# Layer-norm applies rebalanced: attention's XN write split over two steps, and the experts' final normalise moved from GpSimd to the Vector engine

A Trainium2 kernel in raw Bass, reviewed for correctness before it was run.

## The reference

~~~python
import numpy as np
import jax
import jax.numpy as jnp
def _softmax(x, axis=-1):
    return jax.nn.softmax(x, axis=axis)
def _gelu(x):
    return jax.nn.gelu(x, approximate=True)
def _silu(x):
    return jax.nn.silu(x)
def _sigmoid(x):
    return jax.nn.sigmoid(x)
def _layernorm(x, axis=-1, eps=1e-05):
    m = jnp.mean(x, axis=axis, keepdims=True)
    v = jnp.var(x, axis=axis, keepdims=True)
    return (x - m) / jnp.sqrt(v + eps)
def _scatter_add(tgt, idx, src, axis=0):
    return tgt.at[idx].add(src)
def _segment_sum(src, seg, n):
    return jax.ops.segment_sum(src, seg, n)
kernel_name = 'mk_sandwich_d1_jaxref_r8_7c907a'
def setup_inputs(seed: int=0):
    np.random.seed(seed)
    _w = jnp.asarray
    def _L0_attn_setup():
        import jax, jax.numpy as jnp
        import numpy as np
        B, N, C = (32, 64, 128)
        H = 16
        D = C // H
        MAX_SEQ = 64
        BASE = 10000.0
        def _rope_tables(n, d):
            position = jnp.arange(n, dtype=jnp.float32)[:, None]
            div_term = jnp.exp(jnp.arange(0, d, 2, dtype=jnp.float32) * (-np.log(BASE) / d))
            ang = position * div_term
            return (jnp.sin(ang), jnp.cos(ang))
        def _apply_rope(x, sin, cos):
            x1 = x[..., ::2]
            x2 = x[..., 1::2]
            out = jnp.stack([x1 * cos - x2 * sin, x1 * sin + x2 * cos], axis=-1)
            return out.reshape(*x.shape[:-1], -1)
        key = jax.random.key(seed)
        k1, k2, k3, k4, k5 = jax.random.split(key, 5)
        s = 0.02
        return {'x': jax.random.normal(k1, (B, N, C), dtype=jnp.float32), 'w_qkv': jax.random.normal(k2, (3 * C, C), dtype=jnp.float32) * s, 'b_qkv': jax.random.normal(k3, (3 * C,), dtype=jnp.float32) * s, 'w_lepe': jax.random.normal(k4, (C, 1, 3), dtype=jnp.float32) * s, 'b_lepe': jax.random.normal(k5, (C,), dtype=jnp.float32) * s}
    _L0_attn_in = _L0_attn_setup()
    def _L0_ffn_setup():
        import jax, jax.numpy as jnp
        import numpy as np
        E = 8
        TOP_K = 2
        ROUTE_SCALE = 1.0
        ALPHA = 1.702
        LIMIT = 7.0
        D = 128
        F = 128
        B, S = (2, 128)
        def swiglu(h):
            g = jnp.minimum(h[..., ::2], LIMIT)
            l = jnp.clip(h[..., 1::2], -LIMIT, LIMIT)
            return g * jax.nn.sigmoid(ALPHA * g) * (l + 1.0)
        if __name__ == '__main__':
            out = reference(**setup_inputs())
            print(out.shape, out.dtype)
        key = jax.random.key(seed)
        ks = jax.random.split(key, 16)
        sd = 1.0 / np.sqrt(D)
        sf = 1.0 / np.sqrt(F)
        return {'x': jax.random.normal(ks[0], (B, S, D), jnp.float32), 'gate_w': jax.random.normal(ks[1], (E, D), jnp.float32) * sd, 'gate_b': jax.random.normal(ks[2], (E,), jnp.float32) * 0.01, 'w1': jax.random.normal(ks[3], (E, 2 * F, D), jnp.float32) * sd, 'b1': jax.random.normal(ks[4], (E, 2 * F), jnp.float32) * 0.01, 'w3': jax.random.normal(ks[5], (E, 2 * F, D), jnp.float32) * sd, 'b3': jax.random.normal(ks[6], (E, 2 * F), jnp.float32) * 0.01, 'w2': jax.random.normal(ks[7], (E, D, F), jnp.float32) * sf, 'b2': jax.random.normal(ks[8], (E, D), jnp.float32) * 0.01, 'sw1': jax.random.normal(ks[9], (2 * F, D), jnp.float32) * sd, 'sb1': jax.random.normal(ks[10], (2 * F,), jnp.float32) * 0.01, 'sw3': jax.random.normal(ks[11], (2 * F, D), jnp.float32) * sd, 'sb3': jax.random.normal(ks[12], (2 * F,), jnp.float32) * 0.01, 'sw2': jax.random.normal(ks[13], (D, F), jnp.float32) * sf, 'sb2': jax.random.normal(ks[14], (D,), jnp.float32) * 0.01}
    _L0_ffn_in = _L0_ffn_setup()
    _d = {'L0_attn_x': _L0_attn_in['x'], 'L0_attn_w_qkv': _L0_attn_in['w_qkv'], 'L0_attn_b_qkv': _L0_attn_in['b_qkv'], 'L0_attn_w_lepe': _L0_attn_in['w_lepe'], 'L0_attn_b_lepe': _L0_attn_in['b_lepe'], 'L0_ffn_gate_w': _L0_ffn_in['gate_w'], 'L0_ffn_gate_b': _L0_ffn_in['gate_b'], 'L0_ffn_w1': _L0_ffn_in['w1'], 'L0_ffn_b1': _L0_ffn_in['b1'], 'L0_ffn_w3': _L0_ffn_in['w3'], 'L0_ffn_b3': _L0_ffn_in['b3'], 'L0_ffn_w2': _L0_ffn_in['w2'], 'L0_ffn_b2': _L0_ffn_in['b2'], 'L0_ffn_sw1': _L0_ffn_in['sw1'], 'L0_ffn_sb1': _L0_ffn_in['sb1'], 'L0_ffn_sw3': _L0_ffn_in['sw3'], 'L0_ffn_sb3': _L0_ffn_in['sb3'], 'L0_ffn_sw2': _L0_ffn_in['sw2'], 'L0_ffn_sb2': _L0_ffn_in['sb2']}
    _x0 = _d['L0_attn_x']
    _d['L0_attn_x'] = jax.random.normal(jax.random.fold_in(jax.random.key(seed), 1), (16, 512, 128), dtype=_x0.dtype)
    del _x0
    return _d
def reference(L0_attn_x, L0_attn_w_qkv, L0_attn_b_qkv, L0_attn_w_lepe, L0_attn_b_lepe, L0_ffn_gate_w, L0_ffn_gate_b, L0_ffn_w1, L0_ffn_b1, L0_ffn_w3, L0_ffn_b3, L0_ffn_w2, L0_ffn_b2, L0_ffn_sw1, L0_ffn_sb1, L0_ffn_sw3, L0_ffn_sb3, L0_ffn_sw2, L0_ffn_sb2):
    def _L0_attn_ref(x, w_qkv, b_qkv, w_lepe, b_lepe):
        import jax, jax.numpy as jnp
        import numpy as np
        B, N, C = (32, 64, 128)
        H = 16
        D = C // H
        MAX_SEQ = 64
        BASE = 10000.0
        def _rope_tables(n, d):
            position = jnp.arange(n, dtype=jnp.float32)[:, None]
            div_term = jnp.exp(jnp.arange(0, d, 2, dtype=jnp.float32) * (-np.log(BASE) / d))
            ang = position * div_term
            return (jnp.sin(ang), jnp.cos(ang))
        def _apply_rope(x, sin, cos):
            x1 = x[..., ::2]
            x2 = x[..., 1::2]
            out = jnp.stack([x1 * cos - x2 * sin, x1 * sin + x2 * cos], axis=-1)
            return out.reshape(*x.shape[:-1], -1)
        b, n, c = x.shape
        scale = 1.0 / np.sqrt(D)
        sin, cos = _rope_tables(n, D)
        qkv = (x @ w_qkv.T + b_qkv).reshape(b, n, 3, H, D).transpose(2, 0, 3, 1, 4)
        q, k, v = (qkv[0], qkv[1], qkv[2])
        q = jax.nn.elu(q) + 1.0
        k = jax.nn.elu(k) + 1.0
        q = _apply_rope(q, sin, cos)
        k = _apply_rope(k, sin, cos)
        attn = jnp.einsum('bhnd,bhmd->bhnm', q, k) * scale
        attn = jax.nn.softmax(attn, axis=-1)
        attn_out = jnp.einsum('bhnm,bhmd->bhnd', attn, v)
        attn_out = attn_out.transpose(0, 2, 1, 3).reshape(b, n, c)
        v_conv = v.transpose(0, 2, 1, 3).reshape(b, n, c).transpose(0, 2, 1)
        lepe = jax.lax.conv_general_dilated(v_conv, w_lepe, window_strides=(1,), padding=((1, 1),), dimension_numbers=('NCH', 'OIH', 'NCH'), feature_group_count=c) + b_lepe[None, :, None]
        lepe = lepe.transpose(0, 2, 1)
        return attn_out + lepe
    def _L0_ffn_ref(x, gate_w, gate_b, w1, b1, w3, b3, w2, b2, sw1, sb1, sw3, sb3, sw2, sb2):
        import jax, jax.numpy as jnp
        import numpy as np
        E = 8
        TOP_K = 2
        ROUTE_SCALE = 1.0
        ALPHA = 1.702
        LIMIT = 7.0
        D = 128
        F = 128
        B, S = (2, 128)
        def swiglu(h):
            g = jnp.minimum(h[..., ::2], LIMIT)
            l = jnp.clip(h[..., 1::2], -LIMIT, LIMIT)
            return g * jax.nn.sigmoid(ALPHA * g) * (l + 1.0)
        if __name__ == '__main__':
            out = reference(**setup_inputs())
            print(out.shape, out.dtype)
        inp_shape = x.shape
        xt = x.reshape(-1, D)
        logits = xt @ gate_w.T
        scores = jax.nn.softmax(logits.astype(jnp.float32), axis=-1)
        biased = scores + gate_b.astype(jnp.float32)
        idx = jax.lax.top_k(biased, TOP_K)[1]
        weights = (jnp.take_along_axis(scores, idx, axis=-1) * ROUTE_SCALE).astype(x.dtype)
        cw = jnp.sum(jax.nn.one_hot(idx, E, dtype=x.dtype) * weights[..., None], axis=1)
        h1 = jnp.einsum('td,efd->etf', xt, w1) + b1[:, None, :]
        h3 = jnp.einsum('td,efd->etf', xt, w3) + b3[:, None, :]
        a = swiglu(h1 * h3)
        y = jnp.einsum('etf,edf->etd', a, w2) + b2[:, None, :]
        routed = jnp.einsum('te,etd->td', cw, y)
        sh = swiglu((xt @ sw1.T + sb1) * (xt @ sw3.T + sb3))
        shared = sh @ sw2.T + sb2
        return (routed + shared).reshape(inp_shape)
    x = L0_attn_x
    x = x + _layernorm(_L0_attn_ref(_layernorm(x, axis=-1), L0_attn_w_qkv, L0_attn_b_qkv, L0_attn_w_lepe, L0_attn_b_lepe), axis=-1)
    x = x + _layernorm(_L0_ffn_ref(_layernorm(x, axis=-1), L0_ffn_gate_w, L0_ffn_gate_b, L0_ffn_w1, L0_ffn_b1, L0_ffn_w3, L0_ffn_b3, L0_ffn_w2, L0_ffn_b2, L0_ffn_sw1, L0_ffn_sb1, L0_ffn_sw3, L0_ffn_sb3, L0_ffn_sw2, L0_ffn_sb2), axis=-1)
    return x
_drawn_inputs = setup_inputs
def setup_inputs(seed=0):
    import zlib
    import numpy as np
    out = dict(_drawn_inputs(seed))
    spreads = {}
    factors = {'L0_ffn_b1': 8.0,
     'L0_ffn_b3': 8.0,
     'L0_ffn_b2': 22.67,
     'L0_ffn_sb1': 8.0,
     'L0_ffn_sb3': 8.0,
     'L0_ffn_sb2': 8.0}
    for name, (base, spread) in spreads.items():
        noise = np.random.default_rng([zlib.crc32(name.encode()), seed]).standard_normal(out[name].shape)
        drawn = base * np.exp(spread * noise) if base else spread * noise
        out[name] = jnp.asarray(drawn.astype(out[name].dtype))
    for name, factor in factors.items():
        out[name] = (out[name] * factor).astype(out[name].dtype)
    return out
~~~

## The kernel before

This version passed the check below.

Parts that the change does not touch are left out, as marked.

~~~python
import concourse.bass as bass
from concourse import mybir
from contextlib import ExitStack
F32 = mybir.dt.float32
F32R = mybir.dt.float32r
BF16 = mybir.dt.bfloat16
I32 = mybir.dt.int32
U32 = mybir.dt.uint32
U16 = mybir.dt.uint16
ALU = mybir.AluOpType
ACT = mybir.ActivationFunctionType
AX = mybir.AxisListType
P = 128
B, N, C = 16, 512, 128
H, D = 16, 8
QC = N // P
NE, TOPK, F = 8, 2, 128
EXP_ALL = NE + 1
WEIGHTS = 9
BIAS_LOW = 32
ALPHA, LIMIT, EPS = 1.702, 7.0, 1e-5
SCALE = 1.0 / (D ** 0.5)
PARTS = 3
ROWS_QK = PARTS * PARTS * D
ROWS_ALL = ROWS_QK + PARTS
QPARTS = 2 * PARTS - 1
HALF = H // 2
HG = 4
VW = 32
FIRST = 3
ST_BANKS, S_BANKS = 2, 3
TILES = H * QC
SLOTS = H
# ... lines 34 to 54 left out
def attention(nc, x_in, wqkvT, chan, ones, rope_cos, rope_sin, perm, ident, X, IDF, BD, load_weights):
    nc.disable_value_cache = True
    es = ExitStack()
    with es:
        def sb(name, shape, dt):
            return es.enter_context(nc.sbuf_tensor(name, shape, dt))
        def sem(name):
            return es.enter_context(nc.semaphore(name))
        WQKV = sb("WQKV", [P, 3 * C], F32)
        PERM = sb("PERM", [P, P], F32)
        IDB = sb("IDB", [P, P], BF16)
        CHAN = sb("CHAN", [P, 7], F32)
        BP1 = sb("BP1", [P, 2], F32)
        COS = sb("COS", [P, N], F32)
        SIN = sb("SIN", [P, N], F32)
        NHALF = sb("NHALF", [P, QC], F32)
# ... lines 71 to 74 left out
        XN = sb("XN", [P, QC, C], F32)
# ... lines 76 to 80 left out
        Y = sb("Y", [P, 2, QC, C], F32)
        Z = sb("Z", [P, QC, C], F32)
        REC = sb("REC", [P, QC, HG], F32)
        MX = sb("MX", [P, QC, H], F32)
        MP = sb("MP", [P, 2, QC, PARTS, HALF], BF16)
        MR = sb("MR", [P, 2, QC, HALF], F32)
        XT = sb("XT", [P, 2, N], F32)
        EXQ = sb("EXQ", [P, 2, N], F32)
        EL = sb("EL", [P, 2, N], F32)
        ROT = sb("ROT", [P, 2, N], F32)
        RES = sb("RES", [P, 2, N], F32)
        PT = sb("PT", [P, 2, PARTS, N], BF16)
        VT = sb("VT", [P, N + 2], F32)
        TAP = sb("TAP", [P, N], F32)
        LP = sb("LP", [P, 2, N], F32)
        MT = sb("MT", [PARTS * HALF, 2, N], BF16)
        QS = [sb(f"QS{i}", [P, H, N], BF16) for i in range(2)]
        KS = [sb(f"KS{i}", [P, H, N], BF16) for i in range(2)]
        V = [sb(f"V{i}", [P, QC, H, VW], F32) for i in range(2)]
        PR = sb("PR", [P, 2, HG, N], F32)
        OT = sb("OT", [P, 2, N], F32)
        psST = [es.enter_context(nc.psum_tensor(f"psST{i}", [P, N], F32)) for i in range(ST_BANKS)]
        psS = [es.enter_context(nc.psum_tensor(f"psS{i}", [P, N], F32)) for i in range(S_BANKS)]
        psPV = es.enter_context(nc.psum_tensor("psPV", [P, N], F32))
        psM = [es.enter_context(nc.psum_tensor(f"psM{i}", [P, N], F32)) for i in range(2)]
        SCR = [nc.dram_tensor(f"scratch_parts{w}", [2, H, QPARTS, D, N], BF16, kind="Internal").ap() for w in range(2)]
        SCM = nc.dram_tensor("scratch_max", [2, 2, PARTS * HALF, N], BF16, kind="Internal").ap()
# ... lines 108 to 148 left out
        NCONST = 8
        LOADS = 3 * 16 * 2
        MISC = ["xT", "q", "k", "mT1", "O3", "Rq", "Rk", "O0", "lepeT", "mT0", "O1", "vT", "V", "O2"]
        def misc_bank(use):
            return psM[MISC.index(use) % 2]
        READER = {"xT": (2, xT_ready, 1, 1), "mT1": (0, mT_ready, 2, 2), "q": (2, qk_elu[0], 1, 1),
# ... lines 155 to 232 left out
        def _(pe):
# ... lines 234 to 272 left out
            def misc(t, s):
                nxt, prep, prev = t + 1, t + 2, t + (-1)
                if s == 0 and prep.live:
                    misc_freed(pe, t, "xT")
                    pe.wait_ge(xn_ready, prep.done(1, 1))
                    m = misc_bank("xT")
                    for qc in range(QC):
                        last = nc.tensor.transpose(m[:, qc * P:(qc + 1) * P], XN[:, qc, :], IDF[:])
                    last.then_inc(xT_psum, 1)
                if s == 3 and t.live:
                    misc_freed(pe, t, "mT1")
# ... lines 284 to 358 left out
        def _(act):
# ... lines 360 to 364 left out
            def extra(t, s):
# ... lines 366 to 373 left out
                if s == 0 and prep.live:
                    act.wait_ge(xT_psum, prep.done(1, 1))
                    if due(before := (prep + (-2)).done(1, 1)):
                        act.wait_ge(vT_psum, before)
# ... lines 378 to 436 left out
        def _(dve):
            nc.vector.memset(VT[:], 0.0).then_inc(lead, 1)
            dve.wait_ge(consts, 16 * NCONST)
            nc.vector.tensor_copy(IDB[:], IDF[:])
            nc.vector.tensor_scalar(BP1[:], CHAN[:, 0:2], 1.0, None, ALU.add).then_inc(lead, 1)
            dve.wait_ge(lead, 2)
            dve.wait_ge(ones_set, 1)
            def elu(b, w, step):
# ... lines 445 to 453 left out
                nc.vector.scalar_tensor_tensor(out=EL[:, w, :], in0=misc_bank("qk"[w])[:], scalar=BP1[:, w:w + 1],
                                               in1=EXQ[:, w, :], op0=ALU.add, op1=ALU.max).then_inc(qk_elu[w], 1)
            def normalise(b, g, use):
                m = misc_bank(use)[:].rearrange("p (q j v) -> p q j v", q=QC, j=HG)
                dve.wait_ge(oT_psum, b.done(4, g + 1))
# ... lines 459 to 462 left out
                if g == 0:
                    if due(before := b.done(1, -1)):
                        dve.wait_ge(z_ready, before)
                y = Y[:, b.par, :, g * HG * D:(g + 1) * HG * D].rearrange("p q (j d) -> p q j d", j=HG)
                nc.vector.tensor_tensor(y, m[:, :, :, 0:D], REC[:].unsqueeze(3).to_broadcast([P, QC, HG, D]),
                                        ALU.mult).then_inc(o_norm, 1)
            def extra(t, s, j):
                nxt, prep, prev, far = t + 1, t + 2, t + (-1), t + 3
# ... lines 471 to 474 left out
                if s in (6, 7) and j == 0 and prep.live:
# ... lines 476 to 479 left out
                    nc.vector.tensor_tensor(RES[:, w, :], misc_bank(("Rq", "Rk")[w])[:], SIN[:],
                                            ALU.mult).then_inc(rot_sin[w], 1)
                if s == 8 and j == 1 and t.live:
                    normalise(t, 0, "O0")
                if s == 9 and j == 1 and prev.live:
                    dve.wait_ge(lepeT_psum, prev.done(1, 1))
                    dve.wait_ge(o_norm, prev.done(4, 4))
                    nc.vector.tensor_tensor(Y[:, prev.par], misc_bank("lepeT")[:].rearrange("p (q c) -> p q c", q=QC),
                                            Y[:, prev.par],
                                            ALU.add).then_inc(y_ready, 1)
                if s == 11 and j == 1 and t.live:
                    normalise(t, 1, "O1")
                if s == 14 and j == 1 and nxt.live:
                    dve.wait_ge(v_psum, nxt.done(1, 1))
# ... lines 494 to 497 left out
                if s == 15 and j == 1 and t.live:
                    normalise(t, 2, "O2")
                if s == 10 and j == 1 and prev.live:
                    dve.wait_ge(y_ready, prev.done(1, 1))
# ... lines 502 to 504 left out
                if s == 11 and j == 3 and prev.live:
                    dve.wait_ge(stats1, prev.done(1, 1))
                    if due(before := prev.done(1, 0)):
                        dve.wait_ge(z_ready, before)
                    dve.sem_inc(passed, 1)
                    for qc in range(QC):
                        last = nc.vector.bn_aggr(MV1[:, qc, :], ST1[:, qc, :])
                    last.then_inc(aggr1, 1)
                if s == 1 and j == 1 and far.live:
                    dve.wait_ge(x_loaded[far.par], far.done_par(16))
                    for qc in range(QC):
                        last = nc.vector.bn_stats(ST0[:, qc, :], X[:, far.number() * QC + qc, :])
                    last.then_inc(stats0, 1)
                if s == 3 and j == 2 and far.live:
                    dve.wait_ge(stats0, far.done(1, 1))
                    dve.sem_inc(passed, 1)
                    for qc in range(QC):
                        last = nc.vector.bn_aggr(MV0[:, qc, :], ST0[:, qc, :])
                    last.then_inc(aggr0, 1)
                if s == 13 and j == 2 and far.live:
                    dve.wait_ge(rstd0, far.done(1, 1))
                    if due(before := far.done(1, 0)):
                        dve.wait_ge(xT_psum, before)
                    for qc in range(QC):
                        last = nc.vector.tensor_scalar(XN[:, qc, :], X[:, far.number() * QC + qc, :], MV0[:, qc, 0:1],
                                                       RS0[:, qc:qc + 1], ALU.subtract, ALU.mult)
                    last.then_inc(xn_ready, 1)
            def iteration(t):
                nxt = t + 1
                for s in range(SLOTS):
                    for j in range(HG):
                        if nxt.live:
                            k = 4 * s + j
                            dve.wait_ge(s_psum, nxt.done(64, k + 1))
                            if s % HALF == 0 and j == 0:
                                if due(before := nxt.done(5, 0)):
                                    dve.wait_ge(mx_step[s // HALF], before)
                            nc.vector.tensor_reduce(out=MX[:, j, s:s + 1], in_=bank(psS, k)[:], axis=AX.X,
                                                    op=ALU.max).then_inc(s_max, 1)
                        extra(t, s, j)
            everywhere(iteration)(dve)
        @block.gpsimd
        def _(pool):
            nc.gpsimd.memset(NHALF[:], -0.5).then_inc(half_set, 1)
            nc.gpsimd.memset(BD[:], 0.0)
# ... lines 550 to 559 left out
            def split_max(b, hf):
# ... lines 561 to 567 left out
                step = mx_step[hf]
                nc.gpsimd.tensor_scalar(n[0], m, -1.0, 0.0, ALU.mult, ALU.add).then_inc(step, 1)
                pool.wait_ge(step, b.done(5, 1))
                nc.gpsimd.tensor_tensor(r, m, n[0], ALU.add).then_inc(step, 1)
                pool.wait_ge(step, b.done(5, 2))
                pool.sem_inc(passed, 1)
                nc.gpsimd.tensor_scalar(n[1], r, -1.0, 0.0, ALU.mult, ALU.add).then_inc(step, 1)
                pool.wait_ge(step, b.done(5, 3))
                nc.gpsimd.tensor_tensor(r, r, n[1], ALU.add).then_inc(step, 1)
                pool.wait_ge(step, b.done(5, 4))
                pool.sem_inc(passed, 1)
                nc.gpsimd.tensor_scalar(n[2], r, -1.0, 0.0, ALU.mult, ALU.add).then_inc(step, 1)
            def rsqrt(b, MV, VE, RS, aggr, eps, rstd, free):
                pool.wait_ge(aggr, b.done(1, 1))
                pool.sem_inc(passed, 1)
                nc.gpsimd.tensor_scalar(VE[:], MV[:, :, 1], 1.0, EPS, ALU.mult, ALU.add).then_inc(eps, 1)
                pool.wait_ge(eps, b.done(1, 1))
                if due(before := b.done(1, 0)):
                    pool.wait_ge(free, before)
                nc.gpsimd.tensor_tensor(RS[:], VE[:], NHALF[:], ALU.pow).then_inc(rstd, 1)
            def lepe(b):
                pool.wait_ge(lepe_mid, b.done(1, 1))
                for tap, (first, w) in enumerate(((0, 3), (2, 5))):
# ... lines 591 to 593 left out
                    nc.gpsimd.tensor_scalar(TAP[:], VT[:, first:first + N], CHAN[:, w:w + 1], 0.0, ALU.mult,
                                            ALU.add).then_inc(tap_ready, 1)
                    pool.wait_ge(tap_ready, b.done(2, tap + 1))
                    nc.gpsimd.tensor_tensor(LP[:, b.par, :], LP[:, b.par, :], TAP[:], ALU.add).then_inc(tap_added, 1)
            def iteration(t):
                nxt, prep, prev, far = t + 1, t + 2, t + (-1), t + 3
# ... lines 600 to 605 left out
                if prep.live:
                    for w in range(2):
                        pool.wait_ge(qk_elu[w], prep.done(1, 1))
                        if due(before := prep.done(1, 0)):
                            pool.wait_ge(resid[w], before)
                        nc.gpsimd.tensor_tensor(ROT[:, w, :], EL[:, w, :], COS[:], ALU.mult).then_inc(rot_cos[w], 1)
                    for w in range(2):
                        pool.wait_ge(rot_cos[w], prep.done(1, 1))
                        pool.wait_ge(rot_sin[w], prep.done(1, 1))
                        nc.gpsimd.tensor_tensor(ROT[:, w, :], ROT[:, w, :], RES[:, w, :], ALU.add).then_inc(rot_sum[w], 1)
                if nxt.live:
                    split_max(nxt, 0)
                for w in range(2):
                    if prep.live:
                        pool.wait_ge(part1[w], prep.done(1, 1))
                        nc.gpsimd.tensor_tensor(RES[:, w, :], ROT[:, w, :], PT[:, w, 0, :], ALU.subtract).then_inc(resid[w], 1)
                if prep.live:
                    for w in range(2):
                        pool.wait_ge(part2[w], prep.done(1, 1))
                        nc.gpsimd.tensor_tensor(PT[:, w, 2, :], RES[:, w, :], PT[:, w, 1, :], ALU.subtract).then_inc(part3[w], 1)
                if prev.live:
                    rsqrt(prev, MV1, VE1, RS1, aggr1, eps1, rstd1, z_ready)
                    pool.wait_ge(rstd1, prev.done(1, 1))
                    nc.gpsimd.tensor_tensor(SH1[:], MV1[:, :, 0], RS1[:], ALU.mult).then_inc(shift1, 1)
                    pool.wait_ge(shift1, prev.done(2, 1))
                    pool.sem_inc(passed, 1)
                    nc.gpsimd.tensor_scalar(SH1[:], SH1[:], -1.0, 0.0, ALU.mult, ALU.add).then_inc(shift1, 1)
                    pool.wait_ge(shift1, prev.done(2, 2))
                    if due(before := prev.done(1, 0)):
                        pool.wait_ge(x1_ready, before)
                    pool.wait_ge(y_ready, prev.done(1, 1))
                    pool.sem_inc(passed, 1)
                    for qc in range(QC):
                        last = nc.gpsimd.tensor_scalar(Z[:, qc, :], Y[:, prev.par, qc, :], RS1[:, qc:qc + 1],
                                                       SH1[:, qc:qc + 1], ALU.mult, ALU.add)
                    last.then_inc(z_ready, 1)
                    pool.wait_ge(z_ready, prev.done(1, 1))
                    x = X[:, bass.ds(prev.number() * QC, QC), :]
                    nc.gpsimd.tensor_tensor(x, x, Z[:], ALU.add).then_inc(x1_ready, 1)
            everywhere(iteration)(pool)
def experts(nc, W1, W3, W2, GW, GB, BIAS, BD, weights, X, IDF, out):
    es = ExitStack()
    with es:
        def sb(name, shape, dt):
            return es.enter_context(nc.sbuf_tensor(name, shape, dt))
        def sem(name):
            return es.enter_context(nc.semaphore(name))
        LOW = BIAS_LOW
        LAG = 3
        HA_BUFS = 3
        WH = [sb(f"WH{m}", [P, EXP_ALL, 2, F], F32R) for m in range(2)]
        WL = [sb(f"WL{m}", [P, EXP_ALL, 2, F], F32R) for m in range(2)]
        GHL = sb("GHL", [P, 2, NE], F32R)
        LG = sb("LG", [P, QC, NE], F32)
        IOTA = sb("IOTA", [P, NE], F32)
        NHALF = sb("NHALFB", [P, QC], F32)
        ST2 = sb("ST2", [P, QC, 6], F32)
        MV2 = sb("MV2", [P, QC, 2], F32)
        VE2 = sb("VE2", [P, QC], F32)
        RS2 = sb("RS2", [P, QC], F32)
        ST3 = sb("ST3", [P, QC, 6], F32)
        MV3 = sb("MV3", [P, QC, 2], F32)
        VE3 = sb("VE3", [P, QC], F32)
        RS3 = sb("RS3", [P, QC], F32)
        SH3 = sb("SH3", [P, QC], F32)
        XN = sb("XNB", [P, QC, C], F32)
        XH = sb("XH", [P, 2, N], F32R)
        XL = sb("XL", [P, 2, N], F32R)
        GM = sb("GM", [P, QC, 1], F32)
        GE = sb("GE", [P, QC, NE], F32)
        GS = sb("GS", [P, QC, 1], F32)
        GR = sb("GR", [P, QC, 1], F32)
        SC = sb("SC", [P, QC, NE], F32)
        BI = sb("BI", [P, QC, NE], F32)
        TOP = sb("TOP", [P, QC, 8], F32)
        IDX = sb("IDX", [P, QC, 8], U32)
        IDXF = sb("IDXF", [P, QC, TOPK], F32)
        PICK = sb("PICK", [P, TOPK, QC, NE], F32)
        CW = sb("CW", [P, 2, QC, EXP_ALL], F32)
        CWX = sb("CWX", [P, 2, QC, LOW + EXP_ALL], F32R)
        CWT = sb("CWT", [LOW + EXP_ALL, 2, N], F32R)
        BX = sb("BX", [LOW + EXP_ALL, C], F32R)
        BHIGH = sb("BHIGH", [LOW + EXP_ALL, C], F32R)
        A1 = sb("A1", [P, 2, 2, N], F32)
        G = sb("G", [P, 2, N], F32)
        L = sb("L", [P, 2, N], F32)
        TH = sb("TH", [P, 2, N], F32)
        GT = sb("GT", [P, 2, N], F32)
        HA = sb("HA", [P, HA_BUFS, N], F32)
        YW = sb("YW", [P, 2, QC, C], F32)
        ACC = sb("ACC", [P, 2, QC, C], F32)
        Z = sb("ZB", [P, QC, C], F32)
        OUT = sb("OUT", [P, 2, QC, C], F32)
        RING = 6
        psH = [es.enter_context(nc.psum_tensor(f"psH{i}", [P, N], F32)) for i in range(RING)]
        psY = es.enter_context(nc.psum_tensor("psY", [P, N], F32))
        psX = es.enter_context(nc.psum_tensor("psX", [P, N], F32))
        ready = sem("gate_split")
        split = sem("weights_split")
        passed = sem("passedB")
        iota_done, wh_ready = sem("iota_done"), sem("weights_high")
        stats2, aggr2, eps2, rstd2, xn_ready = (sem(s) for s in ("stats2", "aggr2", "eps2", "rstd2", "xn2_ready"))
        stats3, aggr3, eps3, rstd3, z_ready = (sem(s) for s in ("stats3", "aggr3", "eps3", "rstd3", "z3_ready"))
        xT_psum, xh_ready, xl_ready = sem("xT2_psum"), sem("xh_ready"), sem("xl_ready")
        logits_psum, logits_read = sem("logits_psum"), sem("logits_read")
        gate_step = sem("gate_step")
        gate_exp = sem("gate_exp")
        biased = sem("biased")
        cwT_psum, cwT_ready = sem("cwT_psum"), sem("cwT_ready")
        h1_psum, h3_psum = sem("h1_psum"), sem("h3_psum")
        a1_ready, gl_ready = sem("a1_ready"), sem("gl_ready")
        g_clip, l_clip = sem("g_clipped"), sem("l_clipped")
        tanh_done, l_plus = sem("tanh_done"), sem("l_plus")
        gate_done, ha_ready = sem("gate_done"), sem("ha_ready")
        y_psum, y_read = sem("y_psum"), sem("y_read")
        summed = sem("summed")
        shift3, x2_ready = sem("shift3"), sem("x2_ready")
        stored = [sem(f"stored{i}") for i in range(2)]
        GATE_STEPS = 16
        SUMS = NE - 1
        SPLIT_BEFORE = ((1, 4), (3, 1), (4, 3), (5, 3))
        FIRST_SPLITS = len(SPLIT_BEFORE)
        def everywhere(emit):
            def loop(eng):
                for c in range(-1, FIRST):
                    emit(Batch(0, c))
                with eng.Fori(0, (B - 1 - FIRST) // 2) as i:
                    emit(Batch(i, FIRST))
                    emit(Batch(i, FIRST + 1))
                for c in (B - 1, B):
                    emit(Batch(0, c))
            return loop
        block = es.enter_context(nc.Block())
        @block.sync
        def _(sp):
            def iteration(t):
                b = t + (-1)
                if b.live:
                    sp.wait_ge(x2_ready, b.done(1, 1))
                    sp.dma_start(out[bass.ds(b.number() * QC, QC)].rearrange("q p c -> p q c"),
                                 OUT[:, b.par]).then_inc(stored[b.par], 16)
# ... lines 747 to 750 left out
        def _(pe):
# ... lines 752 to 781 left out
            def prepare(b, s):
                if s == 2:
                    pe.wait_ge(xn_ready, b.done(1, 1))
                    if due(before := b.done(1, 0)):
                        pe.wait_ge(cwT_ready, before)
                    for qc in range(QC):
                        last = nc.tensor.transpose(psX[:, qc * P:(qc + 1) * P], XN[:, qc, :], IDF[:])
                    last.then_inc(xT_psum, 1)
                if s == 4:
                    pe.wait_ge(xh_ready, b.done(1, 1))
# ... lines 792 to 822 left out
        def _(act):
# ... lines 824 to 826 left out
            def prepare(b, s):
                if s == 2:
                    act.wait_ge(xT_psum, b.done(1, 1))
                    if due(before := b.done(2 * EXP_ALL, -2 * EXP_ALL)):
                        act.wait_ge(h3_psum, before)
# ... lines 832 to 858 left out
            def weigh(b, e):
                act.wait_ge(y_psum, b.done(EXP_ALL, e + 1))
                if e == 0:
                    act.wait_ge(gate_step, b.done(GATE_STEPS, GATE_STEPS))
                    if due(before := b.done(1, -1)):
                        act.wait_ge(z_ready, before)
                else:
                    if due(before := b.done(SUMS, max(e - 2, 0))):
# ... lines 867 to 899 left out
        def _(dve):
# ... lines 901 to 907 left out
            nc.vector.tensor_tensor(BX[LOW:LOW + EXP_ALL], BD[LOW:LOW + EXP_ALL], BHIGH[LOW:LOW + EXP_ALL].bitcast(F32),
                                    ALU.subtract)
            nc.vector.tensor_tensor(GHL[:, 1], GW[:], GHL[:, 0].bitcast(F32), ALU.subtract).then_inc(ready, 1)
            def split_weights(e):
                dve.wait_ge(wh_ready, 2 + e)
                for m, W in enumerate((W1, W3)):
                    nc.vector.tensor_tensor(WL[m][:, e], W[:, e].rearrange("p (f g) -> p g f", g=2),
                                            WH[m][:, e].bitcast(F32), ALU.subtract)
                nc.vector.tensor_scalar(W2[:, e], W2[:, e], 0.5, None, ALU.mult).then_inc(split, 1)
            def prepare(b, s):
                def step(n):
# ... lines 919 to 929 left out
                if s == (1, 4):
                    dve.wait_ge(rstd2, b.done(1, 1))
                    for qc in range(QC):
                        last = nc.vector.tensor_scalar(XN[:, qc, :], X[:, b.number() * QC + qc, :], MV2[:, qc, 0:1],
                                                       RS2[:, qc:qc + 1], ALU.subtract, ALU.mult)
                    last.then_inc(xn_ready, 1)
                if s == (3, 1):
                    dve.wait_ge(xh_ready, b.done(1, 1))
                    nc.vector.tensor_tensor(XL[:, b.par, :], psX[:], XH[:, b.par, :].bitcast(F32),
                                            ALU.subtract).then_inc(xl_ready, 1)
                if s == (4, 2):
                    dve.wait_ge(logits_psum, b.done(1, 1))
                    nc.vector.tensor_reduce(out=LG[:], in_=psX[:, 0:QC * 2 * NE].rearrange("p (q a e) -> p q e a", q=QC, a=2),
                                            axis=AX.X, op=ALU.add).then_inc(gate_step, 1)
                if s == (4, 3):
                    step(1)
                    nc.vector.tensor_reduce(out=GM[:], in_=LG[:], axis=AX.X, op=ALU.max).then_inc(gate_step, 1)
                if s == (4, 4):
                    step(2)
                    nc.vector.tensor_tensor(GE[:], LG[:], GM[:].to_broadcast([P, QC, NE]), ALU.subtract).then_inc(gate_step, 1)
                if s == (5, 3):
                    dve.wait_ge(gate_exp, b.done(1, 1))
                    nc.vector.tensor_reduce(out=GS[:], in_=GE[:], axis=AX.X, op=ALU.add).then_inc(gate_step, 1)
                if s == (5, 4):
                    step(4)
                    nc.vector.reciprocal(GR[:], GS[:]).then_inc(gate_step, 1)
                if s == (6, 0):
                    step(5)
                    nc.vector.tensor_tensor(SC[:], GE[:], GR[:].to_broadcast([P, QC, NE]), ALU.mult).then_inc(gate_step, 1)
                if s == (6, 1):
                    step(6)
                    nc.vector.tensor_tensor(BI[:], SC[:], GB[:].unsqueeze(1).to_broadcast([P, QC, NE]),
                                            ALU.add).then_inc(gate_step, 1)
                if s == (6, 2):
                    dve.wait_ge(gate_step, b.done(GATE_STEPS, 7))
# ... lines 965 to 983 left out
                if s == (7, 1):
                    step(11)
                    nc.vector.tensor_tensor(PICK[:, 0], PICK[:, 0], PICK[:, 1], ALU.add).then_inc(gate_step, 1)
                if s == (7, 2):
                    step(12)
                    if due(before := b.done(EXP_ALL, -EXP_ALL)):
                        dve.wait_ge(y_read, before)
                    nc.vector.tensor_tensor(CW[:, b.par, :, 0:NE], PICK[:, 0], SC[:], ALU.mult).then_inc(gate_step, 1)
                if s == (7, 3):
                    step(13)
# ... lines 994 to 996 left out
                if s == (7, 4):
                    step(14)
                    nc.vector.tensor_tensor(CWX[:, b.par, :, EXP_ALL:2 * EXP_ALL], CW[:, b.par],
                                            CWX[:, b.par, :, 0:EXP_ALL].bitcast(F32), ALU.subtract).then_inc(gate_step, 1)
                if s == (7, 5):
                    nc.vector.tensor_copy(CWX[:, b.par, :, LOW:LOW + EXP_ALL], CW[:, b.par]).then_inc(gate_step, 1)
            def products(b, e, gl):
                T = (G, L)[gl]
# ... lines 1005 to 1009 left out
                nc.vector.scalar_tensor_tensor(out=T[:, (b.par + e) % 2, :], in0=psH[(4 * e + 2 * gl + 1) % RING][:],
                                               scalar=BIAS[:, 1, gl, e:e + 1], in1=A1[:, (b.par + e) % 2, gl, :],
                                               op0=ALU.add, op1=ALU.mult).then_inc(gl_ready, 1)
            def clip(b, e, gl):
                dve.wait_ge(gl_ready, b.done(2 * EXP_ALL, 2 * e + gl + 1))
# ... lines 1015 to 1020 left out
            def gated(b, e):
                dve.wait_ge(tanh_done, b.done(EXP_ALL, e + 1))
                if due(before := b.done(EXP_ALL, e - 1)):
                    dve.wait_ge(ha_ready, before)
                nc.vector.scalar_tensor_tensor(out=GT[:, (b.par + e) % 2, :], in0=TH[:, (b.par + e) % 2, :], scalar=1.0, in1=G[:, (b.par + e) % 2, :],
                                               op0=ALU.add, op1=ALU.mult).then_inc(gate_done, 1)
            def complete(b):
                dve.wait_ge(y_psum, b.done(EXP_ALL, EXP_ALL))
                dve.wait_ge(summed, b.done(SUMS, SUMS))
                nc.vector.tensor_tensor(ACC[:, b.par], psY[:].rearrange("p (q c) -> p q c", q=QC), ACC[:, b.par],
                                        ALU.add).then_inc(y_read, 1)
            def finish(b, s):
                if s == (2, 3):
                    dve.wait_ge(y_read, b.done(EXP_ALL, EXP_ALL))
                    for qc in range(QC):
                        last = nc.vector.bn_stats(ST3[:, qc, :], ACC[:, b.par, qc, :])
                    last.then_inc(stats3, 1)
                if s == (3, 0):
                    dve.wait_ge(stats3, b.done(1, 1))
                    if due(before := b.done(1, 0)):
                        dve.wait_ge(z_ready, before)
                    dve.sem_inc(passed, 1)
                    for qc in range(QC):
                        last = nc.vector.bn_aggr(MV3[:, qc, :], ST3[:, qc, :])
                    last.then_inc(aggr3, 1)
            def iteration(t):
                nxt, prev = t + 1, t + (-1)
                if not t.live and nxt.live:
                    done = 0
                    for place in ((e, k) for e in range(EXP_ALL) for k in range(6)):
                        if done < FIRST_SPLITS and place in SPLIT_BEFORE:
                            split_weights(done)
                            done += 1
                        prepare(nxt, place)
                    return
                for e in range(EXP_ALL):
                    if isinstance(t.i, int) and t.c == 0 and e + FIRST_SPLITS < EXP_ALL:
                        split_weights(e + FIRST_SPLITS)
                    for k in range(6):
                        if k == 0 and t.live:
                            products(t, e, 0)
                        if k == 1 and e == LAG - 1 and prev.live:
                            complete(prev)
                        if k == 2 and t.live:
# ... lines 1065 to 1079 left out
        def _(pool):
# ... lines 1081 to 1083 left out
            def rsqrt(b, MV, VE, RS, aggr, eps, rstd, free):
                pool.wait_ge(aggr, b.done(1, 1))
                pool.sem_inc(passed, 1)
                nc.gpsimd.tensor_scalar(VE[:], MV[:, :, 1], 1.0, EPS, ALU.mult, ALU.add).then_inc(eps, 1)
                pool.wait_ge(eps, b.done(1, 1))
                if due(before := b.done(1, 0)):
                    pool.wait_ge(free, before)
                nc.gpsimd.tensor_tensor(RS[:], VE[:], NHALF[:], ALU.pow).then_inc(rstd, 1)
            def add(b, e):
                pool.wait_ge(y_read, b.done(EXP_ALL, e + 1))
                if due(before := b.done(SUMS, e - 1)):
                    pool.wait_ge(summed, before)
                nc.gpsimd.tensor_tensor(ACC[:, b.par], ACC[:, b.par], YW[:, e % 2], ALU.add).then_inc(summed, 1)
            def act_out(b, e):
                pool.wait_ge(gate_done, b.done(EXP_ALL, e + 1))
                pool.wait_ge(l_plus, b.done(EXP_ALL, e + 1))
                if due(before := b.done(EXP_ALL, e + 1 - HA_BUFS)):
                    pool.wait_ge(y_psum, before)
                nc.gpsimd.tensor_tensor(HA[:, e % HA_BUFS, :], GT[:, (b.par + e) % 2, :], L[:, (b.par + e) % 2, :], ALU.mult).then_inc(ha_ready, 1)
            def normalise(b):
                pool.wait_ge(rstd3, b.done(1, 1))
                nc.gpsimd.tensor_tensor(SH3[:], MV3[:, :, 0], RS3[:], ALU.mult).then_inc(shift3, 1)
                pool.wait_ge(shift3, b.done(2, 1))
                pool.sem_inc(passed, 1)
                nc.gpsimd.tensor_scalar(SH3[:], SH3[:], -1.0, 0.0, ALU.mult, ALU.add).then_inc(shift3, 1)
                pool.wait_ge(shift3, b.done(2, 2))
                if due(before := b.done(1, 0)):
                    pool.wait_ge(x2_ready, before)
                pool.sem_inc(passed, 1)
                for qc in range(QC):
                    last = nc.gpsimd.tensor_scalar(Z[:, qc, :], ACC[:, b.par, qc, :], RS3[:, qc:qc + 1],
                                                   SH3[:, qc:qc + 1], ALU.mult, ALU.add)
                last.then_inc(z_ready, 1)
            def iteration(t):
                nxt, prev = t + 1, t + (-1)
                for e in range(EXP_ALL):
                    if e == 0 and nxt.live:
                        rsqrt(nxt, MV2, VE2, RS2, aggr2, eps2, rstd2, xn_ready)
                    if e == 3 and prev.live:
                        rsqrt(prev, MV3, VE3, RS3, aggr3, eps3, rstd3, z_ready)
                    if e == 0 and prev.live:
                        act_out(prev, NE)
                    if t.live and e > 0:
                        act_out(t, e - 1)
                    if e < LAG - 1 and prev.live:
                        add(prev, EXP_ALL - LAG + e)
                    if e > LAG and t.live:
                        add(t, e - LAG)
                    if e == 4 and prev.live:
                        normalise(prev)
                    if e == 5 and prev.live:
                        pool.wait_ge(z_ready, prev.done(1, 1))
                        if due(before := (prev + (-2)).done_par(16)):
                            pool.wait_ge(stored[prev.par], before)
                        nc.gpsimd.tensor_tensor(OUT[:, prev.par], X[:, bass.ds(prev.number() * QC, QC), :], Z[:],
                                                ALU.add).then_inc(x2_ready, 1)
            everywhere(iteration)(pool)
def build(nc, x, wqkvT, chan, ones, cos, sin, perm, ident, gate_wT, gate_b, w1T, w3T, w2T, hb, b2, out):
    ctx = ExitStack()
    with ctx:
        def sb(name, shape):
            return ctx.enter_context(nc.sbuf_tensor(name, shape, F32))
        X = sb("X", [P, B * QC, C])
        W1 = sb("W1", [P, EXP_ALL, 2 * F])
        W3 = sb("W3", [P, EXP_ALL, 2 * F])
        W2 = sb("W2", [P, EXP_ALL, C])
        IDF = sb("IDF", [P, P])
        GW = sb("GW", [P, NE])
        GB = sb("GB", [P, NE])
        BIAS = sb("BIAS", [P, 2, 2, EXP_ALL])
        BD = sb("BD", [BIAS_LOW + EXP_ALL, C])
        weights = ctx.enter_context(nc.semaphore("weights_loaded"))
# ... lines 1156 to 1174 left out
_INPUTS = ("x", "wqkvT", "chan", "ones", "cos", "sin", "perm", "ident", "gate_wT", "gate_b", "w1T", "w3T", "w2T", "hb", "b2")
def kernel(**inputs):
# ... lines 1177 to 1199 left out
    for name in _INPUTS:
        v = np.ascontiguousarray(laid[name])
        arrays["in_" + name] = v
        args.append(nc.dram_tensor("in_" + name, v.shape, mybir.dt.from_np(v.dtype), kind="ExternalInput").ap())
    args.append(nc.dram_tensor("out_0", (B * QC, P, C), F32, kind="ExternalOutput").ap())
# ... lines 1205 to 1208 left out
~~~

## The change

The author wants shorter uninterrupted stretches of Vector work in the attention pass, so the four per-chunk XN writes are issued two at a time in slot 13. In the expert pass, the output layer norm leaves GpSimd: the Vector engine computes `(ACC - mean) * rstd` straight into `Z`. That removes the shift buffer `SH3`, its semaphore `shift3` and several small GpSimd instructions. GpSimd keeps the rsqrt and the final residual add.

~~~diff
--- before.py
+++ after.py
@@ -520,16 +520,18 @@
                     dve.sem_inc(passed, 1)
                     for qc in range(QC):
                         last = nc.vector.bn_aggr(MV0[:, qc, :], ST0[:, qc, :])
                     last.then_inc(aggr0, 1)
-                if s == 13 and j == 2 and far.live:
-                    dve.wait_ge(rstd0, far.done(1, 1))
-                    if due(before := far.done(1, 0)):
-                        dve.wait_ge(xT_psum, before)
-                    for qc in range(QC):
+                if s == 13 and j in (0, 2) and far.live:
+                    if j == 0:
+                        dve.wait_ge(rstd0, far.done(1, 1))
+                        if due(before := far.done(1, 0)):
+                            dve.wait_ge(xT_psum, before)
+                    for qc in (j, j + 1):
                         last = nc.vector.tensor_scalar(XN[:, qc, :], X[:, far.number() * QC + qc, :], MV0[:, qc, 0:1],
                                                        RS0[:, qc:qc + 1], ALU.subtract, ALU.mult)
-                    last.then_inc(xn_ready, 1)
+                    if j == 2:
+                        last.then_inc(xn_ready, 1)
             def iteration(t):
                 nxt = t + 1
                 for s in range(SLOTS):
                     for j in range(HG):
@@ -666,9 +668,8 @@
         ST3 = sb("ST3", [P, QC, 6], F32)
         MV3 = sb("MV3", [P, QC, 2], F32)
         VE3 = sb("VE3", [P, QC], F32)
         RS3 = sb("RS3", [P, QC], F32)
-        SH3 = sb("SH3", [P, QC], F32)
         XN = sb("XNB", [P, QC, C], F32)
         XH = sb("XH", [P, 2, N], F32R)
         XL = sb("XL", [P, 2, N], F32R)
         GM = sb("GM", [P, QC, 1], F32)
@@ -718,9 +719,9 @@
         tanh_done, l_plus = sem("tanh_done"), sem("l_plus")
         gate_done, ha_ready = sem("gate_done"), sem("ha_ready")
         y_psum, y_read = sem("y_psum"), sem("y_read")
         summed = sem("summed")
-        shift3, x2_ready = sem("shift3"), sem("x2_ready")
+        x2_ready = sem("x2_ready")
         stored = [sem(f"stored{i}") for i in range(2)]
         GATE_STEPS = 16
         SUMS = NE - 1
         SPLIT_BEFORE = ((1, 4), (3, 1), (4, 3), (5, 3))
@@ -1036,14 +1037,20 @@
                         last = nc.vector.bn_stats(ST3[:, qc, :], ACC[:, b.par, qc, :])
                     last.then_inc(stats3, 1)
                 if s == (3, 0):
                     dve.wait_ge(stats3, b.done(1, 1))
-                    if due(before := b.done(1, 0)):
-                        dve.wait_ge(z_ready, before)
                     dve.sem_inc(passed, 1)
                     for qc in range(QC):
                         last = nc.vector.bn_aggr(MV3[:, qc, :], ST3[:, qc, :])
                     last.then_inc(aggr3, 1)
+                if s == (4, 2):
+                    dve.wait_ge(rstd3, b.done(1, 1))
+                    if due(before := b.done(1, 0)):
+                        dve.wait_ge(x2_ready, before)
+                    for qc in range(QC):
+                        last = nc.vector.tensor_scalar(Z[:, qc, :], ACC[:, b.par, qc, :], MV3[:, qc, 0:1],
+                                                       RS3[:, qc:qc + 1], ALU.subtract, ALU.mult)
+                    last.then_inc(z_ready, 1)
             def iteration(t):
                 nxt, prev = t + 1, t + (-1)
                 if not t.live and nxt.live:
                     done = 0
@@ -1099,22 +1106,8 @@
                 pool.wait_ge(l_plus, b.done(EXP_ALL, e + 1))
                 if due(before := b.done(EXP_ALL, e + 1 - HA_BUFS)):
                     pool.wait_ge(y_psum, before)
                 nc.gpsimd.tensor_tensor(HA[:, e % HA_BUFS, :], GT[:, (b.par + e) % 2, :], L[:, (b.par + e) % 2, :], ALU.mult).then_inc(ha_ready, 1)
-            def normalise(b):
-                pool.wait_ge(rstd3, b.done(1, 1))
-                nc.gpsimd.tensor_tensor(SH3[:], MV3[:, :, 0], RS3[:], ALU.mult).then_inc(shift3, 1)
-                pool.wait_ge(shift3, b.done(2, 1))
-                pool.sem_inc(passed, 1)
-                nc.gpsimd.tensor_scalar(SH3[:], SH3[:], -1.0, 0.0, ALU.mult, ALU.add).then_inc(shift3, 1)
-                pool.wait_ge(shift3, b.done(2, 2))
-                if due(before := b.done(1, 0)):
-                    pool.wait_ge(x2_ready, before)
-                pool.sem_inc(passed, 1)
-                for qc in range(QC):
-                    last = nc.gpsimd.tensor_scalar(Z[:, qc, :], ACC[:, b.par, qc, :], RS3[:, qc:qc + 1],
-                                                   SH3[:, qc:qc + 1], ALU.mult, ALU.add)
-                last.then_inc(z_ready, 1)
             def iteration(t):
                 nxt, prev = t + 1, t + (-1)
                 for e in range(EXP_ALL):
                     if e == 0 and nxt.live:
@@ -1128,10 +1121,8 @@
                     if e < LAG - 1 and prev.live:
                         add(prev, EXP_ALL - LAG + e)
                     if e > LAG and t.live:
                         add(t, e - LAG)
-                    if e == 4 and prev.live:
-                        normalise(prev)
                     if e == 5 and prev.live:
                         pool.wait_ge(z_ready, prev.done(1, 1))
                         if due(before := (prev + (-2)).done_par(16)):
                             pool.wait_ge(stored[prev.par], before)
~~~

## The check

The check is the build for the chip, then a run in the instruction-level simulator with its race detector on. The run must end, and the outputs must be finite and agree with the reference within bounds. The ways it can end:

A. it passes
B. a data race: two accesses to the same memory (SBUF, PSUM or DRAM) that nothing orders, a PSUM bank conflict among them
C. a semaphore race: a wait that different increments can meet, or an increment or clear that is not ordered with a wait and can change what the wait sees
D. deadlock or hang: instructions wait on each other for ever, whether the build finds the cycle, the simulator stops, or the run times out
E. NaN or inf turns up in an output or on the way
F. wrong values: finite, but they differ from the reference by more than the check allows
G. a read of memory that was never written or still holds another tile's data, or an access out of bounds
H. the build refuses the kernel: no space, an operand or instruction that the hardware rules do not allow, or a check of the builder such as low-precision accumulation
I. the chip stops the program with an error

## The review, before the run

**Attention, XN split.** With `for qc in (j, j + 1)` and j in (0, 2), chunks 0,1 and then 2,3 are written, each once. Both waits (`rstd0`, `xT_psum`) sit in the j == 0 half, ahead of the first write. `xn_ready` still rises once per batch, on chunk 3, so PE's `prep.done(1, 1)` keeps its meaning. In-order Vector execution already covered the unsignalled chunks before the change.

The waits come two steps earlier. The only visible Vector signals between (13, 0) and (13, 2) are two `s_max` increments. The GpSimd rsqrt for `far` must sit in the left-out head of its iteration, because the visible rest does not contain it. It needs `aggr0` from (3, 2). `xT_psum` for far-1 is PE work of slot 0. No cycle.

**Experts, `z_ready`.** It still rises once per batch, now from one Vector instruction. Its waiters are:
- GpSimd `rsqrt(..., z_ready)` with `done(1, 0)`, which protects `RS3`. The reader of `RS3` is now the Vector instruction that raises the semaphore.
- ACT `weigh` at e == 0 with `done(1, -1)`, which protects `ACC` of the same parity two batches back. The last reader of that `ACC` is the same Vector group.
- The GpSimd output add with `done(1, 1)`.

**`Z`.** Vector writes it after `x2_ready >= b.done(1, 0)`, which is the previous batch's output add. GpSimd reads it after `z_ready`. For b = 0 the wait is not due. The single buffer is covered both ways.

**`MV3` after the removed wait.** The next `bn_aggr` could overwrite `MV3` while the previous batch still reads it.
- GpSimd reads it in the VE3 step. The pow that raises `rstd3` follows a wait on `eps3`, and Vector waited for that `rstd3` at (4, 2) of the previous iteration.
- The other reader is Vector's own tensor_scalar, earlier in the same queue. It is ordered through `z_ready`, the GpSimd wait at e == 5, later `ha_ready` increments and Vector's `gated` waits.

The read of `MV3` at (4, 2) follows its write through `aggr3`, GpSimd and `rstd3`. The Trainium skill's vector page warns that the pipeline drain alone does not protect such a pointer-scalar read. Here a semaphore chain does.

**`ACC`.** `complete` writes it at (2, 1), and (2, 3) waits for `y_read` at nine. The seven `summed` increments are awaited in `complete`: add(1..5) in the batch's own iteration, then 6 and 7 at e = 0, 1 of the next. No late add can land under the Z read.

**Deadlock at (4, 2).** This is the place that deserves the least trust, since Vector now blocks on GpSimd in mid-iteration.
- `rstd3(prev)` comes at the top of GpSimd's e == 3. Before it lie `act_out(prev, 8)`, `act_out(t, 0)`, `act_out(t, 1)`, adds 6 and 7, and `rsqrt(nxt)`.
- `act_out(t, 1)` needs `gated(t, 1)`. `complete(prev)` at (2, 1) already needs expert 8 finished, so `gated` lags its expert by less than three slots and a step. `gated(t, 1)` is therefore issued before about (4, 1).
- `aggr3` is issued at (3, 0).
- In the other direction, GpSimd waits for `z_ready(prev)` only at e == 5, after `act_out(t, 4)` and `add(t, 2)`. Vector before (4, 2) needs nothing that late.
- The drain iteration t = B runs the same chain with `prev` live.
- The dispatch of `finish` is left out. Its place-tuple argument suggests that it is called at every (e, k).

**Operands and numerics.** The instruction has the same form as the XN one: fp32, two `[P, 1]` scalars, subtract then mult. `(x - m) * r` equals the old `x * r - m * r` up to rounding. One SBUF tensor and one semaphore are dropped, and no visible line still names them. The `passed` increment is absent before the new group, as it is before the existing XN tensor_scalars.

Chances: A 0.91, B 0.025, C 0.01, D 0.03, E 0.003, F 0.01, G 0.003, H 0.007, I 0.002.

Forecast: A

## The result

The version passed the check.

## Which parts matter

Each of these was run through the same check:

- the change without its part at lines 524 to 531 (from `if s == 13 and j == 2 and far.live:`) of the kernel before: passed the check
- the change without its part at lines 722 to 722 (from `shift3, x2_ready = sem("shift3"), sem("x2_ready")`) of the kernel before: passed the check

## Why

**XN in attention.** Slot 13 now writes chunks 0 and 1 at j = 0, then 2 and 3 at j = 2. Both waits stand before the first write. `xT_psum` at `far.done(1, 0)` covers PE's transposes of the previous batch, the last readers of `XN`.

`xn_ready` still rises once per batch, because `if j == 2:` guards the increment. PE waits for `prep.done(1, 1)`, one per batch. Without that guard the count would rise by two per batch, and PE's first wait, for 1, could be met with chunks 2 and 3 unwritten (not run). The run that keeps the old undivided XN block also passed, so the result does not depend on the split.

**The pair `Z` / `z_ready`.** In the expert pass, all increments of `z_ready` now come from Vector, one per batch, on the last of the four `tensor_scalar` instructions.

GpSimd reads `Z` only after `pool.wait_ge(z_ready, prev.done(1, 1))`. Vector rewrites it only after `dve.wait_ge(x2_ready, before)`, with `before` equal to the number of earlier batches. An increment on every chunk could have let GpSimd add a `Z` of which at most one chunk was sure to be new (not run).

**`RS3` and `ACC`.** The GpSimd pow that writes `RS3` is still guarded by `rsqrt(prev, ..., z_ready)`. Its reader is now the Vector group that raises `z_ready`, so the guard fits the new reader.

ACT's first write into `ACC` of the same parity waits for `z_ready` at `b.done(1, -1)`, which covers the normalise of two batches before.

Before the group reads `ACC`, `complete` has waited for all seven `summed` increments. These are add(1) to add(5) in the batch's own iteration, and add(6) and add(7) at e = 0 and 1 of the next.

**`MV3` without its old guard.** The change removes the `z_ready` wait before `bn_aggr`. GpSimd's read of `MV3` completes before `rstd3`, because the pow follows the wait on `eps3`. Vector waits for that `rstd3` at (4, 2), one iteration before the next `bn_aggr` at (3, 0). The other reader is Vector itself, ordered through `z_ready`, the GpSimd wait at e == 5, later `ha_ready` increments and Vector's `gated` waits.

**Progress.** In Vector's order, `bn_aggr` raises `aggr3` at (3, 0), and the wait on `rstd3` comes later, at (4, 2). In GpSimd's order, `rsqrt(prev, ...)` stands at e == 3, and the wait on `z_ready` for `prev` stands at e == 5. So Vector supplies `aggr3` before it waits for `rstd3`, and GpSimd supplies `rstd3` before it waits for that batch's `z_ready`; the `z_ready` wait inside `rsqrt` asks for earlier batches alone.

Ahead of that rsqrt GpSimd issues `act_out(prev, 8)`, `act_out(t, 0)`, `act_out(t, 1)`, two adds and `rsqrt(nxt, ...)`. None needs Vector work later than (4, 2) if `gated`, and whatever raises `l_plus`, keep a constant lag per expert. The completed run confirms that no cycle of waits remained.

Had the new group stood before (3, 0), Vector would have waited for `rstd3` with `aggr3` still behind it in its own queue, a deadlock (not run).

**Numbers.** `(ACC - mean) * rstd` equals the old `ACC * rstd - mean * rstd` apart from rounding, and the outputs stayed within the bounds.

**What is not settled.** The second reduced run only keeps the unused semaphore `shift3`, so it says nothing about the moved normalise. No run left out the `x2_ready` wait or put back the `MV3` guard. Whether each wait is needed, or is already implied by another chain, is therefore open. The place where `finish` and `gated` are called is not printed. That `finish` is reached at (4, 2) follows from the run ending, since nothing else printed raises `z_ready`.

## On a chip

The simulator pass does not show whether the move saves time on a chip. The Trainium skill's page on SBUF says that a Vector `tensor_scalar` in a two-port mode holds the port pair shared with GpSimd for the whole instruction, so the new group may block GpSimd's adds and products; this rests on that page, and nothing shown measures it.

## The review in hindsight

The forecast of a pass was right. The deciding step was to name (4, 2) as the least trusted place to list GpSimd's queue up to e == 3, and to note that "GpSimd waits for `z_ready(prev)` only at e == 5". Given the lag discussed below, that ruled out the cycle that a move of work between engines could have made.

The second deciding step was to look for every remaining reader of `MV3` after the guard was removed, and to order each by a semaphore chain.

The bound on `gated` was inferred: `complete(prev)` at (2, 1) already needs expert 8. This assumes a constant lag per expert, which the printed lines do not show. The review marked the unseen dispatch of `finish` but left this assumption unmarked; the run ended, so it did no harm.

## What to carry to other kernels

When work moves from one engine to another, list every wait on the semaphore that it raises and every buffer that it reads or writes, and check that each old guard still names the engine that now reads or writes. When one signalled group is split in two on one engine whose instructions complete in order, keep the waits before the first half and one increment on the last, so that the count per batch stays the same. For a new wait in mid-iteration, write the queues of every engine in the chain in code order and check that nothing needed to meet the wait stands behind it.
